# A change to a kernel

A Trainium2 kernel in raw Bass. Each change is traced through the code before it is run; then its result is given, and at the end why.

## The inputs

The reference program's inputs, by name, type and shape:

~~~text
L0_attn_x: float32 [4, 1024, 128]
L0_attn_Wq: float32 [6, 128, 128]
L0_attn_bq: float32 [6, 128]
L0_attn_Wk: float32 [6, 128, 128]
L0_attn_bk: float32 [6, 128]
L0_attn_Wv: float32 [6, 128, 128]
L0_attn_bv: float32 [6, 128]
L0_attn_Wo: float32 [6, 128, 128]
L0_attn_bo: float32 [6, 128]
L0_attn_omega: float32 [6, 8, 8]
L0_attn_g1: float32 [6, 128]
L0_attn_be1: float32 [6, 128]
L0_attn_W1: float32 [6, 128, 512]
L0_attn_bf1: float32 [6, 512]
L0_attn_W2: float32 [6, 512, 128]
L0_attn_bf2: float32 [6, 128]
L0_attn_g2: float32 [6, 128]
L0_attn_be2: float32 [6, 128]
L0_ffn_qweights: int32 [6, 128, 128]
L0_ffn_scales: float32 [6, 128, 8]
L0_ffn_biases: float32 [6, 128]
L0_ffn_lora_a: float32 [6, 32, 128]
L0_ffn_lora_b: float32 [6, 128, 32]
L0_ffn_ln_gamma: float32 [3, 128]
L0_ffn_ln_beta: float32 [3, 128]
~~~

## The kernel

This version passes the check below. Parts that the changes do not touch are left out, as marked.

~~~python
import concourse.bass as bass
from concourse import mybir
from contextlib import ExitStack
import numpy as np
F32 = mybir.dt.float32
F32R = mybir.dt.float32r
I32 = mybir.dt.int32
ACT = mybir.ActivationFunctionType
ALU = mybir.AluOpType
LAYERS, HEADS, D, FF, DH, M2 = 6, 16, 128, 512, 8, 8
SEQ, NBLK, CH = 4, 8, 128
TOK = SEQ * CH
TASKS = LAYERS * NBLK
# ... lines 14 to 19 left out
QBLK = 3
# ... lines 21 to 26 left out
STEPS = [("T0", 5, "C"), ("T1", 6, "C"), ("QP", 7, "A"), ("KP", 5, "A"), ("AT", 6, "C"), ("LQ0", 7, "A"),
         ("LQ1", 6, "A"), ("WO", 5, "C"), ("LK0", 7, "A"), ("LK1", 6, "A"), ("VP", 5, "A"), ("HT", 7, "C"),
         ("XD", 6, "D"), ("W1_0", 5, "C"), ("W1_1", 7, "C"), ("W1_2", 6, "C"), ("W1_3", 5, "C"),
         ("W2", 7, "C"), ("KT0", 5, "A"), ("KT1", 6, "A")]
LAG = {"A": 1, "B": 0, "C": -1, "D": -2}
LIMIT = {"A": TASKS, "B": TASKS, "C": TASKS, "D": TASKS - NBLK + 3}
FIRST, LAST = -1, TASKS
LOOP0, LOOPS = 3, (TASKS - 3 - 3) // 2
STEPS_Q = QBLK * NBLK
STEADY_Q = 6, (STEPS_Q - 8) // 2
NORM_IN, NORM_ATTN, NORM_Q, NORM_H = 0, NBLK, 3 * NBLK, 3 * NBLK + STEPS_Q
FRONT = {TASKS - 3: (0, 1), TASKS - 2: (2, 3), TASKS - 1: (4, 5), TASKS: (6,)}
BANK = {s: b for s, b, _ in STEPS}
class It:
    def __init__(self, base, k=None):
        self.base, self.k = base, k
    def val(self, rate, off):
        v = rate * self.base + off
        return v if self.k is None else self.k * (2 * rate) + v
    def active(self, stage):
        return 0 <= self.base + LAG[stage] < LIMIT[stage]
    def par(self, stage):
        return (self.base + LAG[stage]) % 2
    def layer(self, stage):
        b = self.val(1, LAG[stage])
        return b // NBLK
    def blk(self, stage):
        b = self.val(1, LAG[stage])
        return b % NBLK
    def prev(self):
        return It(self.base - 1, self.k)
def fills(step, it):
    bank, n = BANK[step], 0
# ... lines 60 to 62 left out
        upto = it.base if [x[0] for x in STEPS].index(s) <= [x[0] for x in STEPS].index(step) else it.base - 1
        n += max(0, min(upto + LAG[stage], LIMIT[stage] - 1) + 1)
    if it.k is None:
        return n
    assert it.base >= 2
    return it.k * (2 * sum(b == bank for _, b, _ in STEPS)) + n
def wait(eng, sem, value):
    if isinstance(value, int) and value <= 0:
        return
    eng.wait_ge(sem, value)
def norm_number(kind, p):
    if p < 6:
# ... lines 75 to 84 stand in the diff
def pairs(eng, first, loop_from, loops, last, body):
    for j in range(first, loop_from):
        body(It(j))
    with eng.Fori(0, loops) as k:
        for par in range(2):
            body(It(loop_from + par, k))
    for j in range(loop_from + 2 * loops, last + 1):
        body(It(j))
def wait_apart(eng, sem, value, scratch):
    wait(eng, sem, value)
    eng.memset(scratch, 0.0)
def sandwich(nc, x, Wq, bq, Wk, bk, Wv, bv, Wo, bo, omega, g1, be1, W1, bf1, W2, bf2, g2, be2,
             qw, qscale, qbias, lora_a, lora_b, ln_g, ln_b, out):
    ctx = ExitStack()
    def sb(name, shape, dt=F32):
        return ctx.enter_context(nc.sbuf_tensor(name, shape, dt))
    def sem(name):
        return ctx.enter_context(nc.semaphore(name))
    with ctx:
        XT = sb("x_feat", [128, NBLK, TOK])
        XK = sb("x_tok", [128, NBLK, SEQ, D])
# ... lines 106 to 108 left out
        WO = sb("w_o", [128, LAYERS, D])
# ... lines 110 to 112 left out
        G1 = sb("g1_rows", [128, 2, D])
# ... lines 114 to 125 left out
        KEEP = sb("keep_state", [128, TASKS + 1])
# ... lines 127 to 131 left out
        XS = sb("x_feat_cur", [128, TOK])
# ... lines 133 to 139 left out
        VP = sb("v_padded", [128, 2, SEQ, HEADS, 32])
# ... lines 141 to 148 left out
        R = sb("ln_in", [128, SEQ, D])
        N = sb("ln_out", [128, SEQ, D])
# ... lines 151 to 157 left out
        H1B = sb("h1_bias_tok", [128, SEQ, D])
        HFH = sb("h1_feat_hi", [128, TOK], F32R)
        HFL = sb("h1_feat_lo", [128, TOK], F32R)
# ... lines 161 to 163 left out
        CARRY = sb("wait_carrier", [128, 2])
# ... lines 165 to 169 left out
        P = ctx.enter_context(nc.psum_tensor("banks", [128, 8, 512], F32))
        def rows(table, l):
            return table[:, l, :].unsqueeze(1).to_broadcast([128, SEQ, D])
# ... lines 173 to 175 left out
        om_in = sem("omega_in"); wa_in = sem("w_a_in"); bo_in = sem("bo_in"); wv_in = sem("w_v_in")
        w_in = sem("w_in"); q_tables_in = sem("q_tables_in"); q_in = sem("q_in"); x0_in = sem("x0_in")
# ... lines 178 to 184 left out
        n_out = sem("norm_out_ready")
# ... lines 186 to 189 left out
        h_ready = sem("h_ready")
# ... lines 191 to 215 left out
        drained = {b: sem(f"bank{b}_drained") for b in (5, 6, 7)}
        scores_full = sem("scores_full")
        scores_masked = sem("scores_masked")
        av_done = sem("av_done")
# ... lines 220 to 226 left out
        hf_hi = sem("h1_feat_hi_ready")
        wcl_ready = sem("w1_lo_ready")
        xs_ready = sem("xs_ready")
# ... lines 230 to 232 left out
        ln_in = sem("ln_in_ready")
# ... lines 234 to 239 left out
        ln_norm = sem("ln_norm_ready")
        ln_gain = sem("ln_gain_ready")
        ln_out = sem("ln_out_ready")
        h1b_ready = sem("h1b_ready")
        xk_ready = sem("xk_ready")
        def full(eng, step, it):
            wait(eng, filled[BANK[step]], fills(step, it))
        def layer_loaded(eng, it):
            wait(eng, w_in, it.layer("C") * W_LAYER + (W_DMAS - W_LAYER))
        def emptied(eng, step, it):
            wait(eng, drained[BANK[step]], fills(step, it))
        def claim(eng, step, it):
            n = fills(step, it)
            wait(eng, drained[BANK[step]], n - 1 if isinstance(n, int) else n + -1)
        def pipeline(eng, body):
            pairs(eng, FIRST, LOOP0, LOOPS, LAST, body)
# ... lines 256 to 259 left out
        with nc.Block() as block:
            @block.sync
            def _(sp):
                blocks = x.rearrange("s (p i) f -> p i s f", i=CH)
                sp.dma_start(XK[:, 0], blocks[0]).then_inc(x_first, 16)
                for s in range(SEQ):
                    sp.dma_start(XK[:, 1:, s, :], x_dram[s][:, 1:, :]).then_inc(x_rest, 16)
                sp.dma_start(BO[:, 0:LAYERS, :], bo.partition_broadcast(128)).then_inc(bo_in, 16)
                sp.dma_start(WV[:, :, :], Wv.rearrange("l d e -> d l e")).then_inc(wv_in, 16)
                sp.dma_start(BV[:, :, :], bv.partition_broadcast(128)).then_inc(wv_in, 16)
                sp.dma_start(WO[:, :, :], Wo.rearrange("l d e -> d l e")).then_inc(w_in, 16)
# ... lines 271 to 280 left out
                sp.dma_start(QB[:, :, :], qbias.partition_broadcast(128)).then_inc(q_tables_in, 16)
                with nc.allow_non_contiguous_dma(reason="small tables by feature"):
                    sp.dma_start(QG[:, 0, :], ln_g.rearrange("l f -> f l")).then_inc(q_tables_in, 16)
                    sp.dma_start(QG[:, 1, :], ln_b.rearrange("l f -> f l")).then_inc(q_tables_in, 16)
                for l in range(2, LAYERS):
                    wait(sp, xk_ready, NBLK * (l - 1) + 1)
                    for t in range(FT):
                        sp.dma_start(WD[:, l % 2, t, :], W2[l, 128 * t:128 * t + 128, :]).then_inc(w_in, 16)
# ... lines 289 to 291 left out
                for p in range(NBLK):
# ... lines 293 to 295 left out
                    wait(sp, xs_ready, TASKS - NBLK + p + 1)
                    wait(sp, x0_in, 16 * p)
                    sp.dma_start(X1[:, p], blocks[p]).then_inc(x0_in, 16)
                wait(sp, av_done, SEQ * TASKS)
                wait(sp, qk_lo, 3 * SEQ * TASKS)
# ... lines 301 to 307 left out
                for p in range(NBLK):
                    sp.wait_ge(out_ready, p + 1)
                    sp.dma_start(out_blocks[p], XK[:, p]).then_inc(stored, 16)
                sp.wait_ge(stored, 16 * NBLK)
            @block.tensor
            def _(pe):
                pe.wait_ge(consts, 4)
                def transpose_input(it):
                    wait(pe, n_out, it.val(1, NORM_IN + 1))
# ... lines 317 to 323 left out
                def fill(step, it, ins):
                    ins.then_inc(filled[BANK[step]], 1)
# ... lines 326 to 339 left out
                def attend(it, s):
# ... lines 341 to 360 left out
                    ins.then_inc(av_done, 1)
# ... lines 362 to 395 left out
                def lora_b_by_rank():
                    pe.wait_ge(q_in, 64)
                    pe.wait_ge(scores_masked, 16 * TASKS)
# ... lines 399 to 409 left out
                def layers(it):
                    A, B, C, Dd = (it.active(x) for x in "ABCD")
# ... lines 412 to 442 left out
                            ins = nc.tensor.matmul(P[:, BANK["WO"], CH * s:CH * s + CH], AF[:, CH * s:CH * s + CH],
                                                   WO[:, it.layer("C"), :], start=True, stop=True)
# ... lines 445 to 457 left out
                    if A:
                        claim(pe, "VP", it)
                        if it.base == FIRST:
                            pe.wait_ge(wv_in, 32)
                        wait(pe, xs_ready, it.val(1, 2))
                        for s in range(SEQ):
                            ins = nc.tensor.matmul(P[:, BANK["VP"], CH * s:CH * s + CH], XS[:, CH * s:CH * s + CH],
                                                   WV[:, it.layer("A"), :], start=True, stop=True)
# ... lines 466 to 502 left out
                                ins = nc.tensor.matmul(P[:, BANK["W2"], CH * s:CH * s + CH],
                                                       Y[:, f, CH * s:CH * s + CH], WD[:, it.layer("C") % 2, f, :],
                                                       start=(f == 0), stop=(f == FT - 1))
# ... lines 506 to 515 left out
                def q_step(it):
                    if it.base >= 3:
                        pe.wait_ge(n_out, norm_of_step(it, 3) + 1)
                        wait(pe, gelu_done, it.val(1, -3))
                        for s in range(SEQ):
                            ins = nc.tensor.transpose(P[:, 1, CH * s:CH * s + CH], NQ[(it.base - 3) % 2][:, s, :], IDN[:, :])
                        ins.then_inc(gt_full, 1)
                    if 0 <= it.base < STEPS_Q:
                        pe.wait_ge(ht_copied, it.val(1, 1))
                        wait(pe, l1_added, it.val(1, 0))
                        for s in range(SEQ):
                            ins = nc.tensor.matmul(P[:, 2, CH * s:CH * s + CH], HFQ[:, CH * s:CH * s + CH],
                                                   WE[:, it.val(1, 0) // NBLK * 2, :], start=True, stop=True)
                        ins.then_inc(l1_full, 1)
                    if it.base + 1 < STEPS_Q:
                        pe.wait_ge(hs_ready, it.val(1, 2))
                        wait(pe, ht_copied, it.val(1, 1))
                        for s in range(SEQ):
                            ins = nc.tensor.transpose(P[:, 0, CH * s:CH * s + CH], HS[:, s, :], IDN[:, :])
                        ins.then_inc(ht_full, 1)
                    if it.base >= 3:
                        pe.wait_ge(gelu_done, it.val(1, -2))
                        wait(pe, h_ready, it.val(1, NBLK - 3))
                        for s in range(SEQ):
                            ins = nc.tensor.matmul(P[:, 3, CH * s:CH * s + CH], GF[:, CH * s:CH * s + CH],
                                                   WE[:, it.val(1, -3) // NBLK * 2 + 1, :], start=True, stop=True)
                        ins.then_inc(l2_full, 1)
# ... lines 543 to 545 left out
            def _(act):
# ... lines 547 to 553 left out
                def norm(n, par, dst, src):
# ... lines 555 to 558 left out
                    ins.then_inc(n_out, 1)
# ... lines 560 to 564 left out
                def copy_out(it, step, dst, func=ACT.Copy, **kw):
                    full(act, step, it)
                    nc.scalar.activation(dst, P[:, BANK[step], :], func, **kw).then_inc(drained[BANK[step]], 1)
                def front(kind, p):
                    n = norm_number(kind, p)
                    norm(n, n % 2, XK[:, p], XK[:, p] if kind == 1 else X1[:, p])
                def lora_b_by_rank():
                    act.wait_ge(lb_t, 1)
                    for i, ws in enumerate((slice(0, 4), slice(4, NW))):
                        nc.scalar.activation(LBT[:, ws, :].rearrange("p w d -> p (w d)"),
                                             P[0:32, i, 0:D * (ws.stop - ws.start)], ACT.Copy).then_inc(lb_sb, 1)
                def effective_weights():
                    act.wait_ge(we_ps, 1)
                    for i, ws in enumerate((slice(0, 4), slice(4, NW))):
                        nc.scalar.activation(WE[:, ws, :].rearrange("p w d -> p (w d)"),
                                             P[:, 2 + i, 0:D * (ws.stop - ws.start)], ACT.Copy).then_inc(we_sb, 1)
                def lines_squares(it, step, n):
# ... lines 582 to 589 left out
                    ins.then_inc(drained[BANK[step]], 1)
                def normalise_1(it):
# ... lines 592 to 596 left out
                    ins.then_inc(ln_norm, 1)
                def operands_hi(it, s):
                    wait(act, scores_full, it.val(4, s + 1))
                    i = slice(CH * s, CH * s + CH)
                    for par in range(2):
                        nc.scalar.activation(QEH[:, s, :, par, :], PQ[:, it.par("A"), :, i], ACT.Identity,
                                             scale=PARM[:, par:par + 1]).then_inc(qk_hi, 1)
                    nc.scalar.activation(KH[:, :, i], PK[:, :, i], ACT.Copy).then_inc(qk_hi, 1)
                def attn_copy(it, j):
                    wait(act, av_done, it.val(4, 2 * j + 2))
                    nc.scalar.activation(OS[:, 2 * j:2 * j + 2].rearrange("p a b c -> p (a b c)"), P[:, 4, :],
                                         ACT.Copy).then_inc(o_copied, 1)
                def layers(it):
                    A, B, C, Dd = (it.active(x) for x in "ABCD")
                    if A:
# ... lines 612 to 614 left out
                    if A:
                        lines_squares(it, "KP", 1)
                    if it.base == TASKS:
                        lora_b_by_rank()
                    if A:
                        copy_out(it, "LQ0", PQ[:, it.par("A"), 0, :], ACT.Exp)
                        copy_out(it, "LQ1", PQ[:, it.par("A"), 1, :], ACT.Exp)
                    for p in FRONT.get(it.base, ()):
                        front(1, p)
                    if C:
                        normalise_1(it)
                    if A:
# ... lines 627 to 629 left out
                        if it.base + 2 < TASKS:
                            emptied(act, "KP", it)
                            nc.scalar.activation(CA[:, :], WA[:, it.val(1, 2) // NBLK, :], ACT.Copy) \
                                .then_inc(wa_ready, 1)
                        if it.base == FIRST:
                            act.wait_ge(consts, ALL_CONSTS)
                        emptied(act, "LK0", it)
                        emptied(act, "LK1", it)
                        operands_hi(it, 0)
                        operands_hi(it, 1)
                    if it.base == TASKS:
                        effective_weights()
                    if C:
                        full(act, "HT", it)
                        nc.scalar.activation(HFH[:, :], P[:, BANK["HT"], :], ACT.Copy).then_inc(hf_hi, 1)
                    if B:
                        attn_copy(it, 0)
                    if Dd:
                        copy_out(it, "XD", XT[:, it.blk("D"), :])
                    if C:
                        copy_out(it, "W1_0", Y[:, 0, :], ACT.Relu, bias=CB[:, 0:1])
                    if A:
# ... lines 652 to 655 left out
                    for p in FRONT.get(it.base, ())[:1]:
                        front(2, p)
                    if B:
                        if it.base == 0:
                            act.wait_ge(w_in, W_DMAS)
                        emptied(act, "W1_2", it)
                        emptied(act, "W1_3", it)
# ... lines 663 to 666 left out
                    if A:
                        operands_hi(it, 3)
                    for p in FRONT.get(it.base, ())[1:]:
                        front(2, p)
                    if A:
# ... lines 672 to 676 left out
                pipeline(act, layers)
                def norm_step(it, back):
                    j = (it.base - back) % 2
                    wait(act, gt_full, it.val(1, -back - 1))
                    norm(norm_of_step(it, back), parity_of_step(it, back), NQ[j], RQ[j])
                def q_step(it):
                    if it.base >= 3:
                        blk = it.val(1, -3) // NBLK
                        act.wait_ge(gt_full, it.val(1, -2))
                        wait(act, l2_full, it.val(1, -3))
                        nc.scalar.activation(GF[:, :], P[:, 1, :], ACT.Gelu, bias=QG[:, 1, bass.ds(blk, 1)],
                                             scale=QG[:, 0, bass.ds(blk, 1)]).then_inc(gelu_done, 1)
                    if it.base + 1 < STEPS_Q:
# ... lines 690 to 696 stand in the diff
                    norm(it.val(1, NORM_H), it.base % 2, h, h)
                act.wait_ge(av_done, SEQ * TASKS)
                act.wait_ge(q_tables_in, 48)
# ... lines 700 to 710 stand in the diff
                q_step(It(STEPS_Q + 2))
                norm_h(It(1))
                pairs(act, 2, 2, NBLK // 2 - 1, NBLK - 1, norm_h)
            @block.vector
            def _(dve):
                nc.vector.memset(VP[:, :, :, :, :], 0.0).then_inc(zeroed, 1)
                nc.vector.memset(SK[:, :, :, :], 0.0).then_inc(zeroed, 1)
                nc.vector.memset(SF[:, :, :, :], 0.0).then_inc(zeroed, 1)
                def norm_statistics(n, par, src):
                    for s in range(SEQ):
                        nc.vector.bn_stats(ST[:, s, :], src[:, s, :]).then_inc(n_stats, 1)
                    wait(dve, n_var, 2 * n - 2 if isinstance(n, int) else 2 * n + -2)
                    wait_apart(dve, n_stats, 4 * n + 4, CARRY[:, 0:1])
# ... lines 724 to 727 left out
                    nc.vector.tensor_scalar(NNM[:, par, :], NMV[:, par, :, 0], -1.0, None, ALU.mult).then_inc(n_var, 1)
                    nc.vector.tensor_scalar(NVE[:, par, :], NMV[:, par, :, 1], LN_EPS, None, ALU.add).then_inc(n_var, 1)
                def input_block(it):
                    if it.base < NBLK:
                        norm_statistics(it.val(1, NORM_IN), it.base % 2, XK[:, it.val(1, 0)])
                    if it.base >= 2:
                        wait(dve, pre_t, it.val(1, -1))
                        nc.vector.tensor_copy(XT[:, it.val(1, -2), :], P[:, it.base % 2, :]).then_inc(pre_xt, 1)
                dve.wait_ge(x_first, 16)
                input_block(It(0))
                dve.wait_ge(x_rest, 16 * SEQ)
                input_block(It(1))
# ... lines 740 to 742 left out
                nc.vector.tensor_tensor(om[0:64, :, :, 0, :],
                                        OMR[:, :, :].unsqueeze(2).to_broadcast([64, LAYERS, HT_, M2]),
                                        HM8[0:64, :].unsqueeze(1).unsqueeze(3).to_broadcast([64, LAYERS, HT_, M2]),
                                        ALU.mult).then_inc(om_step, 1)
                dve.wait_ge(om_step, 1)
                nc.vector.tensor_scalar(om[0:64, :, :, 1, :], om[0:64, :, :, 0, :], -1.0, None, ALU.mult) \
                    .then_inc(om_step, 1)
                nc.vector.tensor_scalar(WA[64:128, :, 256:384].rearrange("p l (h c) -> p l h c", h=HT_),
                                        HM8[64:128, :].unsqueeze(1).unsqueeze(3)
                                        .to_broadcast([64, LAYERS, HT_, 2 * M2]),
                                        -0.5, None, ALU.mult).then_inc(om_step, 1)
                pairs(dve, 2, 2, NBLK // 2 - 1, NBLK + 1, input_block)
                dve.wait_ge(wa_in, 64)
                nc.vector.tensor_scalar(WA[:, :, 384:386], WA[:, :, 384:386], S_X, None, ALU.mult) \
# ... lines 757 to 760 left out
                def mask(it, s, banks=range(4)):
                    wait(dve, scores_full, it.val(4, s + 1))
                    wait(dve, av_done, it.val(4, s - 1))
                    for g in banks:
                        nc.vector.tensor_tensor(SM[:, s % 2, g, :, :], P[:, g, :].rearrange("p (a i) -> p a i", a=4),
                                                TRI[:, :].unsqueeze(1).to_broadcast([128, 4, 128]),
                                                ALU.mult).then_inc(scores_masked, 1)
                def divide(it, j):
                    full(dve, f"T{j}", it)
                    t = P[:, BANK[f"T{j}"], :].rearrange("p (h c) -> p h c", c=SLOT)
                    nc.vector.tensor_scalar(DN[:, 0, :], t[:, :, DEN], DEN_EPS, None, ALU.add).then_inc(den_step, 1)
                    wait(dve, den_step, it.val(4, 2 * j - 3))
                    nc.vector.reciprocal(DN[:, 1, :], DN[:, 0, :]).then_inc(den_step, 1)
                    wait(dve, den_step, it.val(4, 2 * j - 2))
                    nc.vector.tensor_tensor(AK[:, 2 * j:2 * j + 2, :].rearrange("p s (h d) -> p (s h) d", d=DH),
                                            t[:, :, 0:DH], DN[:, 1, :].unsqueeze(2).to_broadcast([128, 32, DH]),
                                            ALU.mult).then_inc(drained[BANK[f"T{j}"]], 1)
                def statistics(it, n):
                    for s in range(SEQ):
                        nc.vector.bn_stats(ST[:, s, :], R[:, s, :]).then_inc(ln_stats, 1)
                    wait_apart(dve, ln_stats, it.val(8, 4 * n - 8), CARRY[:, 0:1])
                    for s in range(SEQ):
                        nc.vector.bn_aggr(MV[:, s, :], ST[:, s, :]).then_inc(ln_mv, 1)
                    wait(dve, ln_mv, it.val(8, 4 * n - 8))
                    nc.vector.tensor_scalar(VE[:, :], MV[:, :, 1], LN_EPS, None, ALU.add).then_inc(ln_var, 1)
                    if n == 1:
                        wait(dve, ln_shift, it.val(1, -1))
                        nc.vector.tensor_scalar(NM[:, :], MV[:, :, 0], -1.0, None, ALU.mult).then_inc(ln_nm, 1)
                def normalise_2(it):
                    wait(dve, ln_rstd, it.val(2, 0))
                    wait(dve, ln_out, it.val(2, -1))
                    for s in range(SEQ):
                        ins = nc.vector.tensor_scalar(N[:, s, :], R[:, s, :], MV[:, s, 0:1], RS[:, s:s + 1],
                                                      ALU.subtract, ALU.mult)
                    ins.then_inc(ln_norm, 1)
                def operands_lo(it, s):
                    wait(dve, qk_hi, it.val(3 * SEQ, 3 * SEQ + 3 * s + 3))
                    i = slice(CH * s, CH * s + CH)
                    for par in range(2):
                        nc.vector.scalar_tensor_tensor(QEL[:, s, :, par, :], PQ[:, it.par("A"), :, i],
                                                       PARM[:, par:par + 1], QEH[:, s, :, par, :].bitcast(F32),
                                                       ALU.mult, ALU.subtract).then_inc(qk_lo, 1)
                    nc.vector.tensor_tensor(KL[:, :, i], PK[:, :, i], KH[:, :, i].bitcast(F32), ALU.subtract) \
                        .then_inc(qk_lo, 1)
                def add_state(it, j):
                    wait(dve, state_full, it.val(2, 1 + j))
                    wait(dve, state_ready, it.val(2, j - 1))
                    m = it.val(1, 0)
                    sf = SF[:, 2 * j:2 * j + 2].rearrange("p a b c -> p (a b c)")
                    nc.vector.scalar_tensor_tensor(sf, sf, KEEP[:, bass.ds(m, 1)], P[:, 4, :],
                                                   ALU.mult, ALU.add).then_inc(state_added, 1)
                def values(it):
                    full(dve, "VP", it)
                    for s in range(SEQ):
                        dst = VP[:, it.par("A"), s].rearrange("p (a b) (q c) -> p a (b q) c", b=2, c=SLOT)
                        ins = nc.vector.tensor_tensor(
                            dst[:, :, 0::3, 0:DH],
                            P[:, BANK["VP"], CH * s:CH * s + CH].rearrange("p (a b d) -> p a b d", b=2, d=DH),
                            BV[:, it.layer("A"), :].rearrange("p (a b d) -> p a b d", b=2, d=DH), ALU.add)
                    ins.then_inc(drained[BANK["VP"]], 1)
                def residual(it, step, other):
                    full(dve, step, it)
                    nc.vector.tensor_tensor(R[:, :, :], P[:, BANK[step], :].rearrange("p (s e) -> p s e", s=SEQ),
                                            other, ALU.add).then_inc(drained[BANK[step]], 1)
                    emptied(dve, step, it)
                def front(kind, p):
                    n = norm_number(kind, p)
                    if kind == 1:
                        dve.wait_ge(xk_ready, TASKS - NBLK + p + 1)
                        norm_statistics(n, n % 2, XK[:, p])
                    else:
                        dve.wait_ge(n_out, norm_number(1, p) + 1)
                        dve.wait_ge(x0_in, 16 * (p + 1))
                        nc.vector.tensor_tensor(X1[:, p], X1[:, p], XK[:, p], ALU.add).then_inc(x1_ready, 1)
                        dve.wait_ge(x1_ready, p + 1)
                        norm_statistics(n, n % 2, X1[:, p])
                def dequantise():
                    dve.wait_ge(q_in, 64)
                    nc.vector.tensor_scalar(QW, QI, 1.0 / 7.5, -1.0, ALU.mult, ALU.add).then_inc(dq_step, 1)
                    dve.wait_ge(dq_step, 1)
# ... lines 841 to 908 stand in the diff
                        if it.base >= 2:
                            wait(dve, n_out, norm_of_step(it, 2) + 1)
                        r = RQ[it.base % 2]
                        nc.vector.tensor_tensor(r[:, :, :], P[:, 2, :].rearrange("p (s e) -> p s e", s=SEQ),
                                                rows(QB, it.val(1, 0) // NBLK * 2), ALU.add).then_inc(l1_added, 1)
                    if it.base + 2 < STEPS_Q:
                        wait(dve, h_ready, it.val(1, 3))
                        wait(dve, ht_full, it.val(1, 2))
                        nc.vector.tensor_copy(HS[:, :, :], XK[:, it.val(1, 2 + NBLK) % NBLK]).then_inc(hs_ready, 1)
                    if 0 <= it.base < STEPS_Q:
                        wait(dve, l1_added, it.val(1, 1))
                        norm_statistics(norm_of_step(it), parity_of_step(it), RQ[it.base % 2])
                    if it.base == 3:
                        dve.wait_ge(n_out, norm_number(2, 7) + 1)
                        dve.memset(CARRY[:, 0:1], 0.0).then_inc(h_ready, 1)
                    if it.base >= 3:
                        wait(dve, l2_full, it.val(1, -2))
                        wait(dve, hb_ready, it.val(1, -2))
# ... lines 927 to 932 stand in the diff
                        norm_statistics(it.val(1, NORM_H), it.base % 2, XK[:, it.val(1, 0)])
                    if it.base >= 2:
                        wait(dve, n_out, it.val(1, NORM_H - 1))
# ... lines 936 to 952 stand in the diff
                q_step(It(STEPS_Q + 2))
                pairs(dve, 2, 2, NBLK // 2 - 1, NBLK + 1, add_x1)
            @block.gpsimd
            def _(pool):
                def select(t, op, pattern, base, mult, fill, n):
                    pool.wait_ge(consts, n)
                    pool.affine_select(out=t, in_=t, compare_op=op, fill=fill, base=base, pattern=pattern,
                                       channel_multiplier=mult).then_inc(consts, 1)
                def norm_factors(n, par):
                    wait(pool, n_var, 2 * n + 2)
                    wait(pool, n_out, n - 1 if isinstance(n, int) else n + -1)
                    nc.gpsimd.tensor_tensor(NRS[:, par, :], NVE[:, par, :], NHALF[:, :], ALU.pow).then_inc(n_rstd, 1)
                    wait(pool, n_rstd, n + 1)
                    nc.gpsimd.tensor_tensor(NSH[:, par, :], NNM[:, par, :], NRS[:, par, :], ALU.mult) \
# ... lines 967 to 975 left out
                def input_block(it):
                    if it.base < NBLK:
                        norm_factors(it.val(1, NORM_IN), it.base % 2)
                    if it.base >= 1:
                        wait(pool, n_out, it.val(1, NORM_IN))
                        nc.gpsimd.tensor_tensor(XK[:, it.val(1, -1)], XN[(it.base - 1) % 2][:, :, :], rows(BO, 0),
# ... lines 982 to 984 left out
                pairs(pool, 0, 2, NBLK // 2 - 1, NBLK, input_block)
# ... lines 986 to 999 left out
                pool.memset(KEEP[:, 0:TASKS + 1:NBLK], 0.0).then_inc(consts, 1)
                pool.memset(BO[:, LAYERS, :], 0.0).then_inc(consts, 1)
                pool.wait_ge(zeroed, 3)
                for buf in range(2):
                    for s in range(SEQ):
                        for par in range(2):
                            ones = VP[:, buf, s, par::2, SLOT * par + DEN]
                            pool.memset(ones, 1.0).then_inc(consts, 1)
                pool.wait_ge(consts, ALL_CONSTS)
                def rstd(it, n):
                    wait(pool, ln_var, it.val(2, n - 2))
                    nc.gpsimd.tensor_tensor(RS[:, :], VE[:, :], NHALF[:, :], ALU.pow).then_inc(ln_rstd, 1)
                    if n == 1:
                        wait(pool, ln_nm, it.val(1, 0))
                        wait(pool, ln_rstd, it.val(2, -1))
                        nc.gpsimd.tensor_tensor(SHF[:, :], NM[:, :], RS[:, :], ALU.mult).then_inc(ln_shift, 1)
                def affine(it, n, gain, shift, dst):
                    if n == 2:
                        wait(pool, ln_norm, it.val(2, 0))
                        nc.gpsimd.tensor_tensor(N[:, :, :], N[:, :, :], rows(gain, it.layer("C") % 2), ALU.mult) \
                            .then_inc(ln_gain, 1)
                    wait(pool, ln_gain, it.val(2, n - 2))
                    nc.gpsimd.tensor_tensor(dst, N[:, :, :], rows(shift, it.layer("C") % 2), ALU.add) \
                        .then_inc(ln_out, 1)
                    wait(pool, ln_out, it.val(2, n - 2))
                def mask_state(it, j):
                    wait(pool, state_added, it.val(2, 1 + j))
                    wait(pool, keep_ready, it.val(1, 1))
                    nc.gpsimd.tensor_tensor(SK[:, 2 * j:2 * j + 2].rearrange("p a b c -> p (a b) c"),
                                            SF[:, 2 * j:2 * j + 2].rearrange("p a b c -> p (a b) c"),
                                            MK[:, :].unsqueeze(1).to_broadcast([128, 4, 128]),
                                            ALU.mult).then_inc(state_ready, 1)
                def layers(it):
                    A, B, C, Dd = (it.active(x) for x in "ABCD")
                    if it.base == 1:
                        pool.wait_ge(w_in, W_DMAS)
                    for p in FRONT.get(it.base, ()):
                        norm_factors(norm_number(1, p), norm_number(1, p) % 2)
                    if C:
                        layer_loaded(pool, it)
                        rstd(it, 1)
                        affine(it, 1, G1, BE1, H1[:, :, :])
                        nc.gpsimd.tensor_tensor(H1B[:, :, :], H1[:, :, :], rows(BF2, it.layer("C") % 2), ALU.add) \
                            .then_inc(h1b_ready, 1)
                    if B and it.base < TASKS - 1:
                        nc.gpsimd.tensor_tensor(MK[:, :], BDM[:, :],
                                                KEEP[:, bass.ds(it.val(1, 1), 1)].to_broadcast([128, 128]),
                                                ALU.mult).then_inc(keep_ready, 1)
                        mask_state(it, 0)
                    for p in FRONT.get(it.base, ()):
                        norm_factors(norm_number(2, p), norm_number(2, p) % 2)
                    if C:
                        rstd(it, 2)
                    if B and it.base < TASKS - 1:
                        mask_state(it, 1)
                    if C:
                        affine(it, 2, G2, BE2, X2[:, :, :])
                        nc.gpsimd.tensor_tensor(XK[:, it.blk("C")], X2[:, :, :],
                                                rows(BO, it.val(1, -1) // NBLK + 1), ALU.add).then_inc(xk_ready, 1)
                    if B:
                        wait(pool, wc_ready, it.val(2, 2))
                        nc.gpsimd.tensor_tensor(CCL[:, :], WC[:, it.val(1, 0) // NBLK, 0:FF], CCH[:, :].bitcast(F32),
                                                ALU.subtract).then_inc(wcl_ready, 1)
                pipeline(pool, layers)
                def q_step(it):
                    wait(pool, h_ready, it.val(1, 5 if it.base >= 4 else 1))
                    nc.gpsimd.tensor_tensor(HB[:, it.val(1, 0) % 4], XK[:, it.val(1, 0) % NBLK],
                                            rows(QB, it.val(1, 0) // NBLK * 2 + 1), ALU.add).then_inc(hb_ready, 1)
                    norm_factors(norm_of_step(it), parity_of_step(it))
                def factors_h(it):
                    norm_factors(it.val(1, NORM_H), it.base % 2)
                pool.wait_ge(q_tables_in, 48)
                pool.wait_ge(av_done, SEQ * TASKS)
# ... lines 1073 to 1081 stand in the diff
        "L0_attn_W2", "L0_attn_bf2", "L0_attn_g2", "L0_attn_be2", "L0_ffn_qweights", "L0_ffn_scales",
        "L0_ffn_biases", "L0_ffn_lora_a", "L0_ffn_lora_b", "L0_ffn_ln_gamma", "L0_ffn_ln_beta"]
_OUTS = [((4, 1024, 128), "float32")]
def kernel(**inputs):
    import numpy as _np
    import concourse.bacc as _bacc
    from concourse import mybir as _mybir
    from concourse.bass_utils import run_bass_kernel_spmd as _run
    nc = _bacc.Bacc("TRN2", target_bir_lowering=False, num_devices=1)
    arrays, args = {}, []
    for name in _INS:
        a = _np.ascontiguousarray(inputs[name])
        arrays[f"in_{name}_dram"] = a
        args.append(nc.dram_tensor(f"in_{name}_dram", a.shape, _mybir.dt.from_np(a.dtype), kind="ExternalInput").ap())
    for i, (shape, dtype) in enumerate(_OUTS):
        dt = _mybir.dt.from_np(_np.dtype(dtype))
        args.append(nc.dram_tensor(f"out_{i}_dram", shape, dt, kind="ExternalOutput").ap())
# ... lines 1099 to 1102 left out
~~~

## The check

Each version is built for the chip and then run in the instruction-level simulator with its race detector on. The run must end, and the outputs must be finite and agree with the reference within bounds. A version can fail by a data race, a semaphore race, a deadlock, NaN or inf, wrong values, a read of memory that it has not written, or a refusal by the build. The simulator fills memory that was never written with NaN and refuses most reads of bytes that still belong to an earlier tile.

## Change 1, to the kernel above

~~~diff
--- before.py
+++ after.py
@@ -75,10 +75,10 @@
         return NORM_ATTN + 4 * (p // 2) + 2 * (kind - 1) + p % 2
     if p == 6:
         return NORM_ATTN + 12 + kind - 1
-    return NORM_Q - 1 if kind == 1 else NORM_Q + 2
+    return NORM_Q - 1 if kind == 1 else NORM_Q + 1
 def norm_of_step(it, back=0):
-    if it.k is None and it.base - back < 3:
-        return (NORM_Q - 2, NORM_Q, NORM_Q + 1)[it.base - back]
+    if it.k is None and it.base - back < 2:
+        return (NORM_Q - 2, NORM_Q)[it.base - back]
     return it.val(1, NORM_Q - back)
 def parity_of_step(it, back=0):
     return norm_of_step(It(it.base), back) % 2
@@ -690,7 +690,7 @@
                         act.wait_ge(ht_full, it.val(1, 2))
                         wait(act, l1_full, it.val(1, 1))
                         nc.scalar.activation(HFQ[:, :], P[:, 0, :], ACT.Copy).then_inc(ht_copied, 1)
-                    if 4 <= it.base <= STEPS_Q:
+                    if 3 <= it.base <= STEPS_Q:
                         norm_step(it, 1)
                 def norm_h(it):
                     h = XK[:, it.val(1, 0)]
@@ -700,11 +700,11 @@
                 nc.scalar.activation(CARRY[:, 1:2], QG[:, 0, 0:1], ACT.Gelu)
                 q_step(It(-1))
                 q_step(It(0))
+                q_step(It(1))
                 norm_step(It(0), 0)
                 front(1, 7)
-                for j in (1, 2):
-                    q_step(It(j))
-                    norm_step(It(j), 0)
+                q_step(It(2))
+                norm_step(It(1), 0)
                 front(2, 7)
                 pairs(act, 3, *STEADY_Q, STEPS_Q + 1, q_step)
                 norm_h(It(0))
@@ -841,68 +841,6 @@
                     v = QW.rearrange("p w (g c) -> p w g c", c=16)
                     nc.vector.tensor_tensor(v, v, QSC.unsqueeze(3).to_broadcast([128, NW, 8, 16]), ALU.mult) \
                         .then_inc(dq_step, 1)
-                def layers(it):
-                    A, B, C, Dd = (it.active(x) for x in "ABCD")
-                    if A:
-                        emptied(dve, "XD", it.prev())
-                        full(dve, "VP", it.prev())
-                        nc.vector.tensor_copy(XS[:, :], XT[:, it.blk("A"), :]).then_inc(xs_ready, 1)
-                    if C:
-                        divide(it, 0)
-                        divide(it, 1)
-                    if it.prev().active("C"):
-                        normalise_2(it.prev())
-                    if B:
-                        mask(it, 0)
-                    for p in FRONT.get(it.base, ()):
-                        front(1, p)
-                    if C:
-                        wait(dve, xk_ready, it.val(1, -1))
-                        residual(it, "WO", XK[:, it.blk("C")])
-                        statistics(it, 1)
-                        if it.base == TASKS:
-                            dequantise()
-                    if B:
-                        mask(it, 1)
-                    if C:
-                        layer_loaded(dve, it)
-                        wait(dve, ln_norm, it.val(2, -1))
-                        nc.vector.tensor_tensor(N[:, :, :], N[:, :, :], rows(G1, it.layer("C") % 2), ALU.mult) \
-                            .then_inc(ln_gain, 1)
-                    if A:
-                        if it.base == FIRST:
-                            dve.wait_ge(wv_in, 32)
-                        values(it)
-                    if B:
-                        mask(it, 2, (0, 1))
-                    if C:
-                        full(dve, "HT", it)
-                        wait(dve, hf_hi, it.val(1, 0))
-                        nc.vector.tensor_tensor(HFL[:, :], P[:, BANK["HT"], :], HFH[:, :].bitcast(F32),
-                                                ALU.subtract).then_inc(drained[BANK["HT"]], 1)
-                    if B:
-                        mask(it, 2, (2, 3))
-                    if B and it.base < TASKS - 1:
-                        add_state(it, 0)
-                    if A:
-                        operands_lo(it, 0)
-                        operands_lo(it, 1)
-                    for p in FRONT.get(it.base, ())[:1]:
-                        front(2, p)
-                    if B:
-                        mask(it, 3)
-                    for p in FRONT.get(it.base, ())[1:]:
-                        front(2, p)
-                    if A:
-                        operands_lo(it, 2)
-                        operands_lo(it, 3)
-                    if C:
-                        wait(dve, h1b_ready, it.val(1, 0))
-                        residual(it, "W2", H1B[:, :, :])
-                        statistics(it, 2)
-                    if B and it.base < TASKS - 1:
-                        add_state(it, 1)
-                pipeline(dve, layers)
                 def q_step(it):
                     if 0 <= it.base < STEPS_Q:
                         wait(dve, l1_full, it.val(1, 1))
@@ -927,6 +865,80 @@
                         nc.vector.tensor_tensor(XK[:, it.val(1, NBLK - 3) % NBLK],
                                                 P[:, 3, :].rearrange("p (s e) -> p s e", s=SEQ),
                                                 HB[:, it.val(1, 1) % 4], ALU.add).then_inc(h_ready, 1)
+                def first_h():
+                    dve.wait_ge(q_tables_in, 48)
+                    dve.wait_ge(av_done, SEQ * TASKS)
+                    dve.wait_ge(n_out, norm_number(2, 6) + 1)
+                    dve.memset(CARRY[:, 0:1], 0.0).then_inc(h_ready, NBLK - 1)
+                    q_step(It(-2))
+                def layers(it):
+                    A, B, C, Dd = (it.active(x) for x in "ABCD")
+                    if A:
+                        emptied(dve, "XD", it.prev())
+                        full(dve, "VP", it.prev())
+                        nc.vector.tensor_copy(XS[:, :], XT[:, it.blk("A"), :]).then_inc(xs_ready, 1)
+                    if C:
+                        divide(it, 0)
+                        divide(it, 1)
+                    if it.prev().active("C"):
+                        normalise_2(it.prev())
+                    if B:
+                        mask(it, 0)
+                    if it.base < TASKS:
+                        for p in FRONT.get(it.base, ()):
+                            front(1, p)
+                    if C:
+                        wait(dve, xk_ready, it.val(1, -1 if it.base <= NBLK else -NBLK))
+                        wait(dve, ln_norm, it.val(2, -2))
+                        residual(it, "WO", XK[:, it.blk("C")])
+                        statistics(it, 1)
+                        if it.base == TASKS:
+                            for p in FRONT[TASKS]:
+                                front(1, p)
+                            dequantise()
+                    if B:
+                        mask(it, 1)
+                    if C:
+                        layer_loaded(dve, it)
+                        wait(dve, ln_norm, it.val(2, -1))
+                        nc.vector.tensor_tensor(N[:, :, :], N[:, :, :], rows(G1, it.layer("C") % 2), ALU.mult) \
+                            .then_inc(ln_gain, 1)
+                    if A:
+                        if it.base == FIRST:
+                            dve.wait_ge(wv_in, 32)
+                        values(it)
+                    if B:
+                        mask(it, 2, (0, 1))
+                    if C:
+                        full(dve, "HT", it)
+                        wait(dve, hf_hi, it.val(1, 0))
+                        nc.vector.tensor_tensor(HFL[:, :], P[:, BANK["HT"], :], HFH[:, :].bitcast(F32),
+                                                ALU.subtract).then_inc(drained[BANK["HT"]], 1)
+                    if B:
+                        mask(it, 2, (2, 3))
+                    if B and it.base < TASKS - 1:
+                        add_state(it, 0)
+                    if A:
+                        operands_lo(it, 0)
+                        operands_lo(it, 1)
+                    for p in FRONT.get(it.base, ())[:1]:
+                        front(2, p)
+                    if B:
+                        mask(it, 3)
+                    for p in FRONT.get(it.base, ())[1:]:
+                        front(2, p)
+                    if A:
+                        operands_lo(it, 2)
+                        operands_lo(it, 3)
+                    if C:
+                        wait(dve, h1b_ready, it.val(1, 0))
+                        if it.base == TASKS:
+                            first_h()
+                        residual(it, "W2", H1B[:, :, :])
+                        statistics(it, 2)
+                    if B and it.base < TASKS - 1:
+                        add_state(it, 1)
+                pipeline(dve, layers)
                 def add_x1(it):
                     if it.base < NBLK:
                         wait(dve, h_ready, it.val(1, STEPS_Q + 1))
@@ -936,17 +948,12 @@
                         nc.vector.tensor_tensor(XK[:, it.val(1, -2)], XK[:, it.val(1, -2)], X1[:, it.val(1, -2)],
                                                 ALU.add).then_inc(out_ready, 1)
                 normalise_2(It(TASKS))
-                dve.wait_ge(q_tables_in, 48)
-                dve.wait_ge(av_done, SEQ * TASKS)
-                dve.wait_ge(n_out, norm_number(2, 6) + 1)
-                dve.memset(CARRY[:, 0:1], 0.0).then_inc(h_ready, NBLK - 1)
-                for j in (-2, -1, 0):
+                for j in (-1, 0):
                     q_step(It(j))
                 front(1, 7)
                 q_step(It(1))
-                q_step(It(2))
                 front(2, 7)
-                pairs(dve, 3, *STEADY_Q, STEPS_Q, q_step)
+                pairs(dve, 2, *STEADY_Q, STEPS_Q, q_step)
                 add_x1(It(0))
                 q_step(It(STEPS_Q + 1))
                 add_x1(It(1))
@@ -1073,9 +1080,8 @@
                 q_step(It(0))
                 norm_factors(norm_number(1, 7), norm_number(1, 7) % 2)
                 q_step(It(1))
-                q_step(It(2))
                 norm_factors(norm_number(2, 7), norm_number(2, 7) % 2)
-                pairs(pool, 3, 4, (STEPS_Q - 4) // 2, STEPS_Q - 1, q_step)
+                pairs(pool, 2, 4, (STEPS_Q - 4) // 2, STEPS_Q - 1, q_step)
                 pairs(pool, 0, 2, NBLK // 2 - 1, NBLK - 1, factors_h)
 _INS = ["L0_attn_x", "L0_attn_Wq", "L0_attn_bq", "L0_attn_Wk", "L0_attn_bk", "L0_attn_Wv", "L0_attn_bv",
         "L0_attn_Wo", "L0_attn_bo", "L0_attn_omega", "L0_attn_g1", "L0_attn_be1", "L0_attn_W1", "L0_attn_bf1",
~~~

### Trace

1. The diff, hunk by hunk.
 - `norm_number`, `norm_of_step`: front(2,7) becomes `NORM_Q + 1`, and only steps 0 and 1 are special.
 - ACT `q_step`: `norm_step(it, 1)` from base 3 instead of 4.
 - ACT prologue: `q_step(It(1))` precedes `norm_step(It(0), 0)`; step 2's norm leaves the prologue.
 - DVE `layers` moves below `q_step`, and three things in it change: front(1,6) follows `statistics(it, 1)` at TASKS, the `xk_ready` wait varies and a `ln_norm` wait is added, and `first_h()` runs before the last W2 residual.
 - DVE prologue: `first_h` takes over step -2, and step 2 follows front(2,7).
 - Pool prologue: step 2 follows norm 25. Touched: n_out, h_ready, hs_ready, HS, XK, R, CARRY.

2. Numbering. NORM_ATTN = 8 and QBLK = 3. `norm_number(2,6)` = 8+12+1 = 21. Working back, NORM_Q = 3*8 = 24. Step 0 is 22, front(1,7) is 23, step 1 is 24, front(2,7) is 25, and step 2 is `val(1, 24)` = 26. The numbers are contiguous and parities alternate 0,1,0,1,0. Step 3 is 27, and loop base 6 gives 30, parity 0. With back=3 on PE, bases 3, 4, 5 give 22, 24, 26. No number is used twice.

3. Does each engine run the norms in that order?
 - DVE: step 0, front(1,7), step 1, front(2,7), then `pairs(dve, 2, ...)`: 22 to 26.
 - Pool: `q_step(0)`, 23, `q_step(1)`, 25, then `pairs(pool, 2, 4, 22, 47)`, which covers 2, 3, 4..47.
 - ACT: norm_step(0), front(1,7), norm_step(1), front(2,7), then `q_step(3)` with back 1, which is 26. Base 48 does step 47.
 All three agree.

4. Can ACT's `q_step(It(1))` before norm 22 hang? It needs ht_full 3 and l1_full 2.
 - PE `q_step(1)` needs ht_copied 2 (ACT `q_step(0)`), l1_added 1 and hs_ready 3.
 - DVE `q_step(0)` gives l1_added 1 after l1_full 1, and hs_ready 3 after ht_full 2. Neither needs norm 22, so ACT proceeds to it.
 - DVE front(2,7) waits for n_out 24, which ACT's front(1,7) supplies after norm 22.
 - ACT `q_step(2)` needs l1_full 3 and ht_full 4. PE needs ht_copied 3, l1_added 2 and hs_ready 4, all produced by DVE `q_step(1)` and ACT `q_step(1)`. DVE sits before front(2,7)'s end, which none of these need.
 No cycle.

5. Base 3. DVE `q_step(3)` waits l1_full 4; PE needs ht_copied 4 (ACT `q_step(2)`) and l1_added 3 (DVE `q_step(2)`, which waits n_out 23). RQ[1] waits n_out 25, which is norm 24. The memset that lifts h_ready to 8 waits n_out 26; ACT front(2,7) precedes `q_step(3)`. PE's `h_ready` wait at base 3 is 8, met by that memset. NQ[0] for step 2 waits gt_full `val(1,-2)` = 1, raised by PE at base 3 after n_out 23. Pool base 4 wants h_ready 9 = 7+1+1, reached in DVE base 3. Block 7's HS copy at DVE base 5 waits 8. The chain holds.

6. The `xk_ready` wait. In the loop `it.base` is 3 or 4, so the offset stays -1. Only the tail 45..48 takes -8, giving 37..40. Task m = base-1 reads XK[m % 8], last written by task m-8, whose increment is number m-7 = base-8. That is exactly the needed count.
 What else did the stronger wait cover? R is read by `normalise_2(prev)`; the added `ln_norm` at `val(2, -2)` waits for it: base 48 waits 94, two for each of 47 tasks. MV and RS were read by the same instructions. VE's reader is rstd(prev,2), whose ln_rstd was awaited by `normalise_2`. NM waits ln_shift.
 N is reused by `normalise_1` after Pool's rstd(it,1), which follows `wait(pool, ln_out, ...)` of the earlier affine. `normalise_1`'s own waits are among the left-out lines 592 to 596.

7. Front(1,6) after `statistics(it, 1)` at base 48. Pool asks for norm_factors(1,6) before rstd(it,1), and ACT front(1,6) before normalise_1. Does DVE's first statistics need either? Its waits are ln_stats, ln_mv, and ln_shift 47, from prior tasks. So DVE reaches front(1,6), Pool follows with norm 20 and rstd. The front waits xk_ready 47, raised by base 47's Pool pass. ST is rewritten after the `ln_mv` wait has shown its readers done. This ends without a loop.

8. `first_h` before the W2 residual. n_out 22 needs ACT front(2,6), which lies after W1_0's copy. DVE has already done HT, front(2,6) and the gain. Pool does affine 1, h1b, then norm 21. None waits for the W2 residual. av_done 192 needs the attends of base 47 at most, since B is inactive at 48. `dequantise` sits earlier, so effective weights can finish. No deadlock.

9. What does the early h_ready 7 and hs_ready 1 release? HS copies XK[0], whose final value is covered by n_out 22. Pool's q_step still comes after its whole pipeline. PE's q_step(-1) comes after its own layers and writes bank 0, while the W2 residual reads bank 7, a different bank, so the collision rule in the Trainium skill's PSUM page is not met. ACT's HFQ copy then reads bank 0 after ht_full.
 Does HS or HFQ share bytes with R, H1B or MV, still live in the residual? Their definitions are left out; no printed line shows such sharing, and the av_done wait kept in `first_h` still guards whatever attention buffers are involved.

10. Same-engine neighbours. The CARRY memset in `first_h` raises only h_ready, by 7 as before. DVE's later `q_step(-1)` waits ht_full 1 before overwriting HS, so PE's transpose has read it. Closures resolve: `q_step` and `first_h` are defined before `pipeline(dve, layers)` runs. h_ready still rises on DVE only and n_out on ACT only in printed lines.

11. Weighing. Order, numbering, thresholds and removed waits all close on printed lines. The riskiest new access is the early HS write with PE's bank 0 transposes, closed by `dve.wait_ge(n_out, norm_number(2, 6) + 1)` and the av_done wait; the remaining doubt is unseen sharing of HS or HFQ. The weakened `xk_ready` wait is backed by the new `ln_norm` wait. The forecast is a pass.

Verdict before the run: it passes the check (chance of passing: 81 in 100).

### Result

The version passed the check.

## Why change 1 passed

A near version failed with a data race:

~~~text
RaceCondition: Single-core race (core 0)
WRITE(ln_in) without proper synchronization with prior op READ(ln_in) which is DVE instruction #3567, but this WRITE is only synchronized with DVE instructions through #3566.
Prior Instruction I-5936 : DVE TensorScalarPtr wait:S[ln_out_ready]>=93 out=[dt.float32@ln_out_set:[[512, 128], [1, 128]]] in=[dt.float32@ln_in_set:[[512, 128], [1, 128]], dt.float32@ln_mean_var_set:[[8, 128], [1, 1]], dt.float32@ln_rstd_set:[[4, 128], [1, 1]]] op0=AluOpType.subtract reverse0=False op1=AluOpType.mult reverse1=False apply_transpose=False is_tensor_scalar_addr=False is_scalar_tensor_tensor=False is_tensor_tensor_scan=False negate_second_output=False 
[cut]
~~~

From that version to this one:

~~~diff
--- before.py
+++ after.py
@@ -890,4 +890,5 @@
                     if C:
                         wait(dve, xk_ready, it.val(1, -1 if it.base <= NBLK else -NBLK))
+                        wait(dve, ln_norm, it.val(2, -2))
                         residual(it, "WO", XK[:, it.blk("C")])
                         statistics(it, 1)
~~~

The easiest place to break is the reuse of `R`. `residual(it, "WO", ...)` overwrites `R` while `normalise_2(it.prev())`, earlier on the same engine, may still be reading it.

The old `wait(dve, xk_ready, it.val(1, -1))` ordered this indirectly. At base 48 it asked for 47, and Pool raises that only after base 47's `affine`, which waits `ln_norm` for 2*47 = 94. The change lowers the count in the tail: at base 48 it is 40. That still covers the old `XK` block, but no longer the readers of `R`.

The added `wait(dve, ln_norm, it.val(2, -2))` asks for 94 at base 48, and `normalise_2` raises the 94th on its last instruction.

The near version lacks exactly this line. Its message names a write of `ln_in` against a `normalise_2` read carrying `ln_out_ready` >= 93, which is 2*47 - 1, so the read belongs to base 47's task and the write is likely the WO residual at base 48. The write was ordered only through #3566, the reader being #3567.

The rule comes from the message: program order on DVE did not count as ordering. The Trainium skill's VectorE page likewise denies that the drain makes same-engine read-after-write safe. The chip was not run.

The trace in hindsight. The forecast was right. Step 6 decided it: it asked what else the stronger `xk_ready` wait covered, named `R` and its reader, and gave 94 at base 48.

Step 3 is false in two places. It has Pool's pairs as "`pairs(pool, 2, 4, 22, 47)`" covering "4..47"; `STEPS_Q` is 3*8 = 24, so the call is `pairs(pool, 2, 4, 10, 23)`, covering 2 to 23. "Base 48 does step 47" should be base 24 doing step 23. The order of the early norms, 22 to 26, is unaffected.

Step 7 is loose where it puts the waits of the first `statistics` at base 48 down to prior tasks. That holds for `ln_shift` 47; the `ln_stats` and `ln_mv` waits ask for 8*48 - 4 = 380, which is 376 from 47 tasks plus four of this task's own DVE instructions. They still need neither Pool nor ACT, so its conclusion stands.

Step 6 left `normalise_1`'s own waits open and step 9 the sharing of `HS` or `HFQ`, both resting on left-out lines. The pass shows no fault there in the simulator.

To carry over. When a semaphore wait is lowered to the count its own buffer needs, list the other buffers it ordered through another engine, same-engine readers included, and find for each the wait that now covers its reuse.
